# A change to a kernel

A Trainium2 kernel in Tile. Each change is traced through the code before it is run; then its result is given, and at the end why.

## The inputs

From the reference program:

~~~python
kernel_name = 'mk_conv_preact_d2_conv_nchw256_f8a961'
def setup_inputs(seed: int = 0):
    np.random.seed(seed)
    _w = jnp.asarray
    def _rec_inputs():
        import jax
        import jax.numpy as jnp
        _gk = jax.random.key(seed)
        x = -0.0002928 + 1 * jax.random.normal(jax.random.fold_in(_gk, 1), (4, 256, 64, 64), jnp.float32)
        return x
    x = _rec_inputs()
    def _L0_conv_setup():
        import jax, jax.numpy as jnp
        import numpy as np
        from jax import lax
        NUM_HEADS = 8
        HEAD_DIM = 32
        DIM = NUM_HEADS * HEAD_DIM
        SR = 2
        B, H, W = (4, 64, 64)
        key = jax.random.key(seed)
        ks = jax.random.split(key, 6)
        x = jax.random.normal(ks[0], (B, DIM, H, W), dtype=jnp.float32)
        Wq = jax.random.normal(ks[1], (DIM, DIM), dtype=jnp.float32) * (1.0 / np.sqrt(DIM))
        Wk = jax.random.normal(ks[2], (DIM, DIM, SR, SR), dtype=jnp.float32) * (1.0 / np.sqrt(DIM * SR * SR))
        Wv = jax.random.normal(ks[3], (DIM, DIM, SR, SR), dtype=jnp.float32) * (1.0 / np.sqrt(DIM * SR * SR))
        rel_h = jax.random.normal(ks[4], (1, NUM_HEADS, HEAD_DIM, 1, H // SR), dtype=jnp.float32)
        rel_w = jax.random.normal(ks[5], (1, NUM_HEADS, HEAD_DIM, W // SR, 1), dtype=jnp.float32)
        return {'x': x, 'Wq': Wq, 'Wk': Wk, 'Wv': Wv, 'rel_h': rel_h, 'rel_w': rel_w}
    _L0_conv_all = _L0_conv_setup()
    _L0_conv_in = {k: v for k, v in _L0_conv_all.items() if k in ('Wq', 'Wk', 'Wv', 'rel_h', 'rel_w', )}
    del _L0_conv_all
    def _L1_conv_setup():
        import jax, jax.numpy as jnp
        import numpy as np
        from jax import lax
        DIM = 256
        NUM_HEADS = 8
        AREA = 4
        HEAD_DIM = DIM // NUM_HEADS
        def _conv1x1(x, w, b):
            return jnp.einsum('bchw,oc->bohw', x, w) + b[None, :, None, None]
        def _dwconv7(x, w, b):
            y = lax.conv_general_dilated(x, w, window_strides=(1, 1), padding=[(3, 3), (3, 3)], dimension_numbers=('NCHW', 'OIHW', 'NCHW'), feature_group_count=x.shape[1])
            return y + b[None, :, None, None]
        key = jax.random.key(seed)
        ks = jax.random.split(key, 7)
        B, C, H, W = (4, DIM, 64, 64)
        x = jax.random.normal(ks[0], (B, C, H, W), dtype=jnp.float32)
        s = 0.02
        w_qkv = jax.random.normal(ks[1], (3 * C, C), dtype=jnp.float32) * s
        b_qkv = jnp.zeros((3 * C,), dtype=jnp.float32)
        w_pe = jax.random.normal(ks[2], (C, 1, 7, 7), dtype=jnp.float32) * s
        b_pe = jnp.zeros((C,), dtype=jnp.float32)
        w_proj = jax.random.normal(ks[3], (C, C), dtype=jnp.float32) * s
        b_proj = jnp.zeros((C,), dtype=jnp.float32)
        return {'x': x, 'w_qkv': w_qkv, 'b_qkv': b_qkv, 'w_pe': w_pe, 'b_pe': b_pe, 'w_proj': w_proj, 'b_proj': b_proj}
    _L1_conv_all = _L1_conv_setup()
    _L1_conv_in = {k: v for k, v in _L1_conv_all.items() if k in ('w_qkv', 'b_qkv', 'w_pe', 'b_pe', 'w_proj', 'b_proj', )}
    del _L1_conv_all
    return {
        "x": x,
        "L0_conv_Wq": _L0_conv_in["Wq"],
        "L0_conv_Wk": _L0_conv_in["Wk"],
        "L0_conv_Wv": _L0_conv_in["Wv"],
        "L0_conv_rel_h": _L0_conv_in["rel_h"],
        "L0_conv_rel_w": _L0_conv_in["rel_w"],
        "L1_conv_w_qkv": _L1_conv_in["w_qkv"],
        "L1_conv_b_qkv": _L1_conv_in["b_qkv"],
        "L1_conv_w_pe": _L1_conv_in["w_pe"],
        "L1_conv_b_pe": _L1_conv_in["b_pe"],
        "L1_conv_w_proj": _L1_conv_in["w_proj"],
        "L1_conv_b_proj": _L1_conv_in["b_proj"],
    }
~~~

## The kernel

This version passes the check below. Parts that the changes do not touch are left out, as marked.

~~~python
from collections import deque
from contextlib import ExitStack
import concourse.bass as bass
import concourse.tile as tile
from concourse import mybir
from concourse.masks import make_identity
from concourse._compat import with_exitstack
FP = mybir.dt.float32
I32 = mybir.dt.int32
AF = mybir.ActivationFunctionType
ALU = mybir.AluOpType
AX = mybir.AxisListType
P = 128
B, C, HH, WW = 4, 256, 64, 64
N = HH * WW
CT = C // P
NH, HD = 8, 32
NAREA = 4
TA = N // NAREA
RA = HH // NAREA
MK = 1024
NKT = MK // P
CH = 512
NCH = N // CH
RC = CH // WW
HALO = 3
RH = HH // 2
PW = WW + 2 * HALO
RP = RA + 2 * HALO
XP = WW + 8
TY, TX, NY, XT, NP, TC = 16, 2, 4, WW // 2 + 4, 88, 8
BY, BX = 2 * 16 + 5, 2 + 7
NTAP = 49
EPS = 1e-5
# ... lines 35 to 42 stand in the diff
    tc: tile.TileContext,
    x: bass.AP,
    wq0: bass.AP,
    wk0: bass.AP,
    wv0: bass.AP,
    relh: bass.AP,
    relw: bass.AP,
    wqkv: bass.AP,
    bqkv: bass.AP,
    wpe: bass.AP,
    bpe: bass.AP,
    wproj: bass.AP,
    bproj: bass.AP,
    out: bass.AP,
    bad: bass.AP,
):
    nc = tc.nc
    V, S, G, T = nc.vector, nc.scalar, nc.gpsimd, nc.tensor
    const = ctx.enter_context(tc.tile_pool(name="const", bufs=1))
    pool = ctx.enter_context(tc.tile_pool(name="work", bufs=1))
    psum = ctx.enter_context(tc.tile_pool(name="psum", bufs=1, space=bass.MemoryType.PSUM))
    dram = ctx.enter_context(tc.tile_pool(name="dram", bufs=1, space=bass.MemoryType.DRAM))
    xv = x.rearrange("b (t p) n -> b p t n", p=P)
    ov = out.rearrange("b (t p) n -> b p t n", p=P)
    xmid = [[dram.tile([P, CT, CH], FP, name=f"xmid_{b}_{c}") for c in range(NCH)] for b in range(B)]
    vala = [[dram.tile([4, HD, NH, 4 * TX, XT], FP, name=f"vala_{b}_{a}") for a in range(NAREA)] for b in range(B)]
    vals = [dram.tile([HH + 2 * HALO, TX, C, XT], FP, name=f"vals_{b}") for b in range(B)]
    conv = [dram.tile([C, HD, NY, WW // TX], FP, name=f"conv_{b}") for b in range(B)]
    bands = dram.tile([C // TC, BY, BX, TC], FP, name="bands")
    mats = [dram.tile([NP, 2, TY, TX * TC], FP, name=f"mats_{k}") for k in range(C // TC)]
    def chunk_tile(name):
        return pool.tile([P, CT, CH], FP, tag="chunk", name=name, bufs=6)
    def load_chunk(b, c, name):
# ... lines 76 to 82 stand in the diff
    wkv = const.tile([P, 2, CT, 4, C], FP, tag="wkv", name="wkv")
    wk0_sb, wv0_sb = wkv[:, 0], wkv[:, 1]
    wqkv_sb = const.tile([P, CT, 3, C], FP, name="wqkv_sb")
    wp_sb = const.tile([P, CT, C], FP, name="wp_sb")
    nc.sync.dma_start(wk0_sb, wk0.rearrange("(t p) k o -> p t k o", p=P))
    nc.sync.dma_start(wv0_sb, wv0.rearrange("(t p) k o -> p t k o", p=P))
    nc.sync.dma_start(wq0_sb, wq0.rearrange("(t p) o -> p t o", p=P))
    relh_sb = const.tile([P, CT, 32], FP, name="relh_sb")
    relw_sb = const.tile([P, CT, 32], FP, name="relw_sb")
    nc.sync.dma_start(relh_sb, relh.rearrange("(t p) j -> p t j", p=P))
    nc.sync.dma_start(relw_sb, relw.rearrange("(t p) j -> p t j", p=P))
    nc.sync.dma_start(wqkv_sb, wqkv.rearrange("(t p) k o -> p t k o", p=P))
    nc.sync.dma_start(wp_sb, wproj.rearrange("(t p) o -> p t o", p=P))
# ... lines 96 to 107 left out
    G.affine_select(
        out=gmat, in_=gmat, compare_op=ALU.is_ge, fill=0.0, base=7,
        pattern=[[8, P // 8], [0, 8]], channel_multiplier=-1,
    )
    gmat = gmat.rearrange("p g e -> p (g e)")
    neghalf = const.tile([P, CT], FP, name="neghalf")
    G.memset(neghalf, -0.5)
    ones = const.tile([P, HD], FP, name="ones")
    G.memset(ones, 1.0)
    eps = const.tile([P, 1], FP, name="eps")
    G.memset(eps, EPS)
    sums = const.tile([P, 2, len(BLOCKS) * UNITS], FP, name="sums")
    def product(out, lhsT, rhs, start, stop):
# ... lines 121 to 128 stand in the diff
        return psum.tile([P, CH], FP, tag="side", name=name, bufs=1)
    plan = {}
    def at(g, j, f):
        g, j = g + int(j // NKT), int(j % NKT)
        plan.setdefault((g, j), []).append(f)
    side = deque()
    now, last = [-1], len(BLOCKS) * UNITS * NKT
    def task(parts, f, *args):
        side.append([parts, f(*args)])
    def soon_tasks(tasks):
        for n, (parts, f, *args) in enumerate(tasks):
            side.insert(1 + n, [parts, f(*args)])
    def advance():
        side[0][0] -= 1
        next(side[0][1], None)
        if side[0][0] == 0:
            side.popleft()
    def need(made, key):
        while key not in made:
            advance()
        return made[key]
    stats, norms = {}, {}
    def stats_of(key):
        if key not in stats:
            stats[key] = pool.tile([P, CT, NCH, 6], FP, tag="st", name=f"st_{key[0]}{key[1]}", bufs=2)
        return stats[key]
    def plan_norm(key, g, j):
        name = f"{key[0]}{key[1]}"
        made = {}
        def aggregate():
            for tag, cols in (("mv", 2), ("gmean", 1), ("dev", 1), ("gvar", 1)):
                shape = [P, CT, cols] if cols > 1 else [P, CT]
                made[tag] = pool.tile(shape, FP, tag=tag, name=f"{tag}_{name}", bufs=2)
            mv = made["mv"]
            for t in range(CT):
# ... lines 164 to 177 stand in the diff
            shift, rstd = norm[:, 0, :], norm[:, 1, :]
            G.tensor_tensor(rstd, made["gvar"], neghalf, ALU.pow)
            G.tensor_tensor(shift, made["gmean"], rstd, ALU.mult)
            G.tensor_scalar(shift, shift, -1.0, None, ALU.mult)
            norms[key] = shift, rstd
        at(g, j, aggregate)
        at(g, j + 1, means)
        at(g, j + 3, variances)
    def normalize(key, dst, src, t, by_vector=False):
        shift, rstd = norms[key]
        if by_vector:
            V.tensor_scalar(dst, src, rstd[:, t : t + 1], shift[:, t : t + 1], ALU.mult, ALU.add)
            return
        S.activation(dst, src, AF.Identity, bias=shift[:, t : t + 1], scale=rstd[:, t : t + 1])
    qs, ks, vs, atts, dens, avs = {}, {}, {}, {}, {}, {}
    spare = []
    def k_tile(key):
# ... lines 195 to 230 stand in the diff
            return
        den_sb = pool.tile([P, CH], FP, tag="den", name="den_sb", bufs=1)
        few = pool.tile([P, 2, CH // HD], FP, tag="few", name="few", bufs=2)
        rows = dram.tile([4, CH], FP, tag="rows", name=f"rows_{g}", bufs=4)
        S.copy(den_sb, dens.pop(g))
        G.dma_start(rows, den_sb[0:P:HD, :])
        G.dma_start(few[:, 0, :], rows.rearrange("h (q n) -> (h q) n", n=CH // HD))
        made = {}
        def reciprocals():
            rb = made["rb"] = pool.tile([P, CH], FP, tag="rb", name="rb", bufs=1)
            recs = dram.tile([4, CH], FP, tag="recs", name=f"recs_{g}", bufs=4)
            V.reciprocal(few[:, 1, :], few[:, 0, :])
            V.tensor_reduce(sums[:, :, g], few, AX.X, ALU.add)
            G.dma_start(recs.rearrange("h (q n) -> (h q) n", n=CH // HD), few[:, 1, :])
            for h in range(4):
# ... lines 246 to 253 stand in the diff
        return atts[key]
    def plan_a(b, u, prep):
        key = ("A", b)
        early = prep - (5 if b else 0)
        areas = {}
        seen = {}
        def look(c):
            seen[c] = first[c] if b == 0 else load_chunk(b, c, "xs")
        def add_stats(c):
            for t in range(CT):
                V.bn_stats(out=stats_of(key)[:, t, c, :], in_=seen[c][:, t, :])
        taps = {}
        def load(a):
            areas[a] = [first[2 * a + half] if b == 0 else load_chunk(b, 2 * a + half, "xa") for half in range(2)]
        def make_taps(a, n):
# ... lines 269 to 272 left out
            normalize(
                key,
# ... lines 275 to 278 left out
            if n == 7:
                areas.pop(a)
        def make_k(a, qd):
            if "k" not in taps:
                taps["k"] = k_tile(key)
            k, ps = taps["k"], ps_side(f"k0ps_{b}_{a}_{qd}")[:, :256]
# ... lines 285 to 292 left out
            S.copy(k[:, qd, a * 256 : (a + 1) * 256], ps)
            if a == NAREA - 1:
                rows = k[:, qd, :].rearrange("p (i j) -> p i j", j=32)
                V.tensor_add(rows, rows, relh_sb[:, qd : qd + 1, :].to_broadcast([P, 32, 32]))
                V.tensor_add(rows, rows, relw_sb[:, qd, :].unsqueeze(2).to_broadcast([P, 32, 32]))
                if qd == 1:
                    ks[key] = k
        def make_v(a, m):
            if "v" not in taps:
                taps["v"] = v_tile(key)
            v, ps = taps["v"], ps_side(f"v0ps_{b}_{a}_{m}")[:, :C]
# ... lines 304 to 311 left out
            S.copy(v[:, 2 * a + m, :], ps)
            if a == NAREA - 1 and m == 1:
                vs[key] = v
        for c in range(NCH):
            at(early + c // 2, 4 * (c % 2), lambda c=c: look(c))
            at(early + c // 2, 4 * (c % 2) + 3, lambda c=c: add_stats(c))
        plan_norm(key, early + 4 if b != 1 else 0, 1)
        for a in range(NAREA):
            g = prep + (2 + 3.1 * a if b else 6 + 2.2 * a)
            at(0, int(NKT * (g - 1.6)), lambda a=a: load(a))
            for n in range(8):
                at(0, int(NKT * (g - 1.1)) + n, lambda a=a, n=n: make_taps(a, n))
            for n in range(2):
                at(0, int(NKT * (g + 0.6 * n)), lambda a=a, n=n: task(4, make_k, a, n))
                at(0, int(NKT * (g + 0.6 * n + 1.2)), lambda a=a, n=n: task(4, make_v, a, n))
# ... lines 327 to 329 left out
        def norm_chunk(c, t):
            normalize(key, hqs[c][:, t, :], hqs[c][:, t, :], t)
        def make_q(c, qd):
            if qd == 0:
                made_q[c] = pool.tile([P, 2, CH], FP, tag="q", name=f"q0_{b}_{c}", bufs=2)
            hq, ps = hqs[c], ps_side(f"q0ps_{b}_{c}_{qd}")
# ... lines 336 to 341 left out
            S.copy(made_q[c][:, qd, :], ps)
            if qd == 1:
                qs["A", b, c] = made_q.pop(c)
                hqs.pop(c)
# ... lines 346 to 349 left out
        def store_chunk(c):
            xc = xcs.pop(c)
# ... lines 352 to 354 left out
        for c in range(NCH):
# ... lines 356 to 364 left out
        return [
            (
                n % 2,
                lambda n=n: need(qs, ("A", b, n // 2))[:, n % 2, :],
                lambda: need(ks, key),
                lambda: need(vs, key),
                lambda n=n: att_of(("A", b, n // 2)),
            )
            for n in range(UNITS)
        ]
    def plan_b(b, u):
        key = ("B", b)
# ... lines 377 to 381 left out
        def norm(a, t):
            normalize(key, hs[a][:, t, :], hs[a][:, t, :], t)
        kvs, vcs = {}, {}
        def make_k(a, qd, half):
            if qd == 0 and half == 0:
                kvs["k"] = k_tile(("B", b, a))
            k, ps = kvs["k"], ps_side(f"k1ps_{b}_{a}_{qd}_{half}")
# ... lines 389 to 395 left out
            S.activation(
# ... lines 397 to 404 left out
        def make_v(a, n):
            if n == 0:
                kvs["v"] = v_tile(("B", b, a))
            v, vc = kvs["v"], vcs.pop((a, n))
            V.transpose(
                out=v[:, :, 2 * n * HD : 2 * (n + 1) * HD].rearrange("p j (h x) -> p h j x", h=2),
# ... lines 411 to 414 left out
        def make_q(c, qd):
            if qd == 0:
                kvs["q"] = pool.tile([P, 2, CH], FP, tag="q", name=f"q1_{b}_{c}", bufs=2)
            q, ps = kvs["q"], ps_side(f"q1ps_{b}_{c}_{qd}")
# ... lines 419 to 426 left out
            S.activation(q[:, qd, :], ps, AF.Identity, bias=bqkv_sb[:, 0, qd : qd + 1])
# ... lines 428 to 439 left out
        for c in range(NCH):
# ... lines 441 to 458 left out
        def add_conv(c, ts=range(CT)):
            cv, att = rest[c], atts["B", b, c]
            for t in ts:
                V.scalar_tensor_tensor(
                    by_column(cv[:, t, :]), by_column(cv[:, t, :]), bpe_sb[:, t : t + 1],
                    att[:, t, :].rearrange("p (q f) -> p q f", f=TX), ALU.add, ALU.add,
                )
        def project(c, to):
            cv, ps = rest[c], ps_side(f"ops_{b}_{c}_{to}")
            for t in range(CT):
                product(
                    ps, lhsT=wp_sb[:, t, to * P : (to + 1) * P], rhs=cv[:, t, :], start=(t == 0), stop=(t == CT - 1)
# ... lines 471 to 474 left out
            x_to = xm[:, to, :].rearrange("p (q f) -> p q f", f=TX)
            V.scalar_tensor_tensor(x_to, by_column(ps), bproj_sb[:, to : to + 1], x_to, ALU.add, ALU.add)
            if to == 1:
                rest.pop(c)
                nc.sync.dma_start(ov[b][:, :, c * CH : (c + 1) * CH], made_x.pop(c))
        def project_last(c):
            cv, xm, ps = rest[c], made_x[c], [ps_pair("ops")[:, 0, :] for _ in range(CT)]
            for t in range(CT):
                if t == CT - 1:
                    divide(len(units) - 1, units[-1])
                    add_conv(c, [t])
                    for n in range(2):
                        V.tensor_reduce(sums[:, n, len(units) - 1 :], spare[n], AX.X, ALU.add)
                for to in range(CT):
                    product(
# ... lines 490 to 496 stand in the diff
            count = ps_pair("count")[0:1, 0, 0:1]
            T.matmul(count, lhsT=least, rhs=ones[:, 0:1], start=True, stop=True)
            for to in range(CT):
                x_to = xm[:, to, :].rearrange("p (q f) -> p q f", f=TX)
                V.scalar_tensor_tensor(x_to, by_column(ps[to]), bproj_sb[:, to : to + 1], x_to, ALU.add, ALU.add)
                nc.sync.dma_start(ov[b][:, to, c * CH : (c + 1) * CH], xm[:, to, :])
                if to == 0:
                    V.tensor_scalar(bad, count, -1.0, float(P), ALU.mult, ALU.add)
        for c in range(NCH):
            g, j = u + 2 * c + 3, 5
            if b == B - 1 and c == NCH - 1:
                for t in range(CT):
                    at(g - 2, 2 + t, lambda c=c, t=t: load_rest(c, t))
# ... lines 510 to 512 left out
                continue
# ... lines 514 to 517 left out
            at(g, j + 2, lambda c=c: soon_tasks([(2, project, c, to) for to in range(CT)]))
        return [
# ... lines 520 to 526 left out
            for n in range(UNITS)
        ]
    def plan_zeros(g):
        def zeros():
            width = vals[0][0].rearrange("f c x -> (f c x)").shape[0] // P
            zero = pool.tile([P, max(3 * width, BY * BX * C // P)], FP, tag="rows", name="zero", bufs=2)
# ... lines 533 to 535 left out
            for b in range(B):
                for lo, hi in ((0, HALO), (HALO + HH, HH + 2 * HALO)):
                    nc.sync.dma_start(
                        vals[b][lo:hi].rearrange("r f c x -> (r f c x)").rearrange("(p n) -> p n", p=P),
                        zero[:, : (hi - lo) * width],
# ... lines 541 to 550 left out
        def matrices(k, dcs):
# ... lines 552 to 563 left out
            if TX + 5 in dcs:
                nc.sync.dma_start(mats[k], made.pop(k))
# ... lines 566 to 571 left out
    def plan_values(b, c, start):
# ... lines 573 to 578 left out
        def values(t):
# ... lines 580 to 583 left out
            ps = ps_side(f"vals_ps_{b}_{c}_{t}")
# ... lines 585 to 591 left out
            S.activation(
# ... lines 593 to 609 left out
        when = int(start * NKT)
# ... lines 611 to 616 left out
    shares = deque((b, k) for b in range(B) for k in range(C // TC))
    def load_share(must):
# ... lines 619 to 621 left out
        for c in range(NCH):
            if must:
                need(stored, (b, c))
            elif (b, c) not in stored:
                return
        shares.popleft()
        row, size = C * XT, TC * XT
# ... lines 629 to 633 left out
        else:
            band = pool.tile([NP, 2, TY, TX * TC], FP, tag="band", name=f"band_{b}_{k}", bufs=2)
            xs = pool.tile([NP, 2, NY, TC, XT], FP, tag="rows", name=f"rows_{b}_{k}", bufs=2)
# ... lines 637 to 647 left out
    def convolve(b, n):
        size = NY * WW // TX
        ps = ps_side(f"conv_ps_{b}_{n}")
        for k in range(2):
            band, xs = loaded.pop((b, 2 * n + k))
            for i in range(2):
                for half in range(2):
                    for m in range(4):
                        T.matmul(
                            ps[HD * m : HD * m + HD, (2 * k + i) * size : (2 * k + i + 1) * size].rearrange(
# ... lines 658 to 666 left out
        S.copy(out.rearrange("p i y -> p (i y)"), ps)
# ... lines 668 to 672 left out
    def plan_conv(b, n, start):
        when = int(start * NKT)
        room = 3 if b else 2
        for _ in range(room if n == 0 else 0):
            at(0, when - 8, lambda: len(loaded) < room and load_share(True))
        at(0, when, lambda: task(2, convolve, b, n))
    units = []
    for i, (layer, b) in enumerate(BLOCKS):
        u = i * UNITS
        if layer == "A":
            units += plan_a(b, u, u - UNITS)
            plan_norm(("B", b), u + UNITS + 1, 7)
        else:
            units += plan_b(b, u)
    plan_zeros(2)
    for b in range(B):
        for c in range(NCH):
# ... lines 690 to 698 stand in the diff
    for g, j in sorted(k for k in plan if k[0] < 0):
        do(g, j)
        while side:
            advance()
    engines = mybir.EngineType
# ... lines 704 to 753 stand in the diff
@with_exitstack
def general_path(
    ctx: ExitStack,
    tc: tile.TileContext,
    x: bass.AP,
    wq0: bass.AP,
    wk0: bass.AP,
    wv0: bass.AP,
    relh: bass.AP,
    relw: bass.AP,
    wqkv: bass.AP,
    bqkv: bass.AP,
    wpe: bass.AP,
# ... lines 767 to 770 left out
):
    nc = tc.nc
    V, S, G, T = nc.vector, nc.scalar, nc.gpsimd, nc.tensor
    const = ctx.enter_context(tc.tile_pool(name="gconst", bufs=1))
    pool = ctx.enter_context(tc.tile_pool(name="gwork", bufs=1))
    psum = ctx.enter_context(tc.tile_pool(name="gpsum", bufs=1, space=bass.MemoryType.PSUM))
    xv = x.rearrange("b (t p) n -> b p t n", p=P)
    ov = out.rearrange("b (t p) n -> b p t n", p=P)
    def load_x(b):
        tiles = []
        for a in range(NAREA):
            xt = pool.tile([P, CT, TA], FP, tag="x", name=f"x_{a}", bufs=5)
            nc.sync.dma_start(xt, xv[bass.ds(b, 1)].rearrange("o p t n -> p (o t) n")[:, :, a * TA : (a + 1) * TA])
            tiles.append(xt)
# ... lines 785 to 790 left out
    S.dma_start(wk0_sb, wk0.rearrange("(t p) k o -> p t k o", p=P))
    S.dma_start(wv0_sb, wv0.rearrange("(t p) k o -> p t k o", p=P))
    S.dma_start(wq0_sb, wq0.rearrange("(t p) o -> p t o", p=P))
    relh_sb = const.tile([P, CT, 32], FP, name="relh_sb")
    relw_sb = const.tile([P, CT, 32], FP, name="relw_sb")
    S.dma_start(relh_sb, relh.rearrange("(t p) j -> p t j", p=P))
    S.dma_start(relw_sb, relw.rearrange("(t p) j -> p t j", p=P))
# ... lines 798 to 826 left out
    def ps_small(name):
        return psum.tile([P, CH], FP, tag="m", name=name, bufs=1)
    def ps_wide(name):
        return psum.tile([P, 2, CH], FP, tag="s", name=name, bufs=3)
# ... lines 831 to 834 left out
    T.matmul(bv_ps[:, :C], lhsT=ones_row, rhs=bv_row, start=True, stop=True)
# ... lines 836 to 841 left out
    def group_stats(st, name):
# ... lines 843 to 845 left out
        mean_ps = ps_small(f"gm_{name}")
        T.matmul(mean_ps[:, :CT], lhsT=gmat, rhs=mv[:, :, 0], start=True, stop=True)
# ... lines 848 to 853 left out
        var_ps = ps_small(f"gv_{name}")
        T.matmul(var_ps[:, :CT], lhsT=gmat, rhs=dev, start=True, stop=True)
# ... lines 856 to 860 left out
    def normed(xtiles, mean, rstd, r0, r1, name):
        h = pool.tile([P, CT, RP * WW], FP, tag="h", name=f"h_{name}", bufs=2)
        for a in range(NAREA):
            lo, hi = max(r0, a * RA), min(r1, (a + 1) * RA)
            if lo < hi:
                for t in range(CT):
                    V.tensor_scalar(
                        h[:, t, (lo - r0) * WW : (hi - r0) * WW],
                        xtiles[a][:, t, (lo - a * RA) * WW : (hi - a * RA) * WW],
# ... lines 870 to 873 left out
    def pair_tiles(tag, cols, bufs, name):
        return [pool.tile([P, cols], FP, tag=tag, name=f"{name}_{s}", bufs=bufs) for s in range(2)]
    def k_tiles(name):
        tiles = pair_tiles("k", MK, 6, name)
# ... lines 878 to 881 left out
    def v_tile(name):
        v = pool.tile([P, NKT, NH // 2, 3, HD], FP, tag="v", name=name, bufs=2)
        for kt in range(NKT):
            G.memset(v[:, kt, :, 1, :], 1.0)
        return v
    def by_head_pairs(ap):
        return ap.rearrange("p (g e d) -> p g e d", e=2, d=HD)
    def spread_heads(tiles, cols, ps, bias):
        for i in range(4):
            dst = tiles[i % 2][64 * (i // 2) : 64 * (i // 2) + 32, cols]
            rows = slice(32 * i, 32 * i + 32)
            if bias is None:
                (S.copy if i < 2 else V.tensor_copy)(dst, ps[rows, :])
            elif i < 2:
                S.activation(dst, ps[rows, :], AF.Identity, bias=bias[rows, :])
            else:
                V.tensor_scalar_add(dst, ps[rows, :], bias[rows, :])
    def project_heads(tiles, cols, w, h, hcols, bias, name, wide=False):
        ps = ps_any(name, wide)
        for t in range(CT):
            T.matmul(ps, lhsT=w[:, t, :], rhs=h[:, t, hcols], start=(t == 0), stop=(t == CT - 1))
        spread_heads(tiles, cols, ps, bias)
    def max_item(u, n):
        qt, half = n // 2, n % 2
# ... lines 906 to 908 left out
        for i in range(2):
            T.matmul(
# ... lines 911 to 918 left out
        V.tensor_reduce(u.nm, u.mx, AX.X, ALU.max, negate=True)
    def max_rows(u):
        ps = ps_small("nm_rows")
        for i in range(2):
            r = 32 + 64 * i
            for qt in range(4):
                T.matmul(
# ... lines 926 to 928 left out
            S.copy(u.q[r : r + 1, :], ps[r : r + 1, :])
    def probs(u, kt):
        s = ps_wide("s_exp")
        for i in range(2):
            rows = slice(64 * i, 64 * i + 33)
            T.matmul(
                s[:, i, :], lhsT=u.k[rows, kt * P : (kt + 1) * P], rhs=u.q[rows, :],
# ... lines 936 to 938 left out
        S.activation(p, s, AF.Exp, scale=SCALE)
        return p
    def weighted(u, av, kt, p):
        for i in range(2):
            T.matmul(
                av[64 * i : 64 * i + 64, :], lhsT=u.v[:, kt, 2 * u.qd + i, u.s : u.s + 2, :],
                rhs=p[:, i, :], start=(kt == 0), stop=(kt == NKT - 1),
            )
    def divide(u, av):
        rc = pool.tile([P, CH], FP, tag="rc", name="rc", bufs=2)
        for i in range(2):
            o = slice(64 * i + 32 * u.s, 64 * i + 32 * u.s + 32)
            d = slice(64 * i + 32 - 32 * u.s, 64 * i + 64 - 32 * u.s)
            V.reciprocal(rc[o, :], av[d, :])
            row = 32 * (u.s + 2 * i)
            V.tensor_mul(u.att[row : row + 32, u.qd, :], av[o, :], rc[o, :])
    def attend(groups, side):
        units = [PairUnit(g, g % 2, s) for g in range(len(groups)) for s in range(2)]
        def open_unit(u):
            q, k, u.v_of, u.att_of = groups[u.group]()
            u.q, u.k = q[u.s], k[u.s]
        open_unit(units[0])
        for n in range(8):
            max_item(units[0], n)
        max_join(units[0])
        max_rows(units[0])
        for ui, u in enumerate(units):
            nx = units[ui + 1] if ui + 1 < len(units) else None
            u.v, u.att = u.v_of(), u.att_of()
            av = psum.tile([P, CH], FP, tag="av", name="av", bufs=1)
            todo = side.get(ui, [])
            done = 0
            before = None
            for j in range(NKT):
                p = probs(u, j)
                if nx is not None:
# ... lines 975 to 982 left out
                if before is not None:
                    weighted(u, av, j - 1, before)
                before = p
                upto = (len(todo) * (j + 1)) // NKT
                for f in todo[done:upto]:
                    f()
                done = upto
            weighted(u, av, NKT - 1, before)
            divide(u, av)
    def att_tile(name):
        return pool.tile([P, CT, CH], FP, tag="att", name=name, bufs=3)
    def layer0(b, xs):
# ... lines 995 to 1001 left out
        for a in range(NAREA):
# ... lines 1003 to 1011 left out
            for qd in range(2):
                ps = ps_any(f"k0ps_{a}_{qd}", True)[:, :256]
                for n in range(8):
                    t, u, w = n // 4, n // 2 % 2, n % 2
                    T.matmul(
# ... lines 1017 to 1022 left out
                for i in range(4):
                    rows = slice(32 * i, 32 * i + 32)
                    dst = ks[qd][i % 2][64 * (i // 2) : 64 * (i // 2) + 32, a * 256 : (a + 1) * 256]
                    V.tensor_add(
                        dst.rearrange("p (i j) -> p i j", j=32), kp[rows],
                        relw_sb[rows, qd, 8 * a : 8 * a + 8].unsqueeze(2).to_broadcast([32, 8, 32]),
                    )
            for m in range(2):
                ps = ps_any(f"v0ps_{a}_{m}", True)[:, :C]
                for n in range(8):
                    t, u, w = n // 4, n // 2 % 2, n % 2
                    T.matmul(
# ... lines 1035 to 1037 left out
                S.copy(v[:, 2 * a + m, :, 0::2, :], by_head_pairs(ps))
# ... lines 1039 to 1042 left out
        def make_q(g, wide=False):
            c, qd = g // 2, g % 2
            qs[g] = pair_tiles("q", CH, 4, f"q0_{g}")
            project_heads(
                qs[g], slice(0, CH), wq0_sb[:, :, qd * P : (qd + 1) * P], hs[c // 2],
                slice((c % 2) * CH, (c % 2 + 1) * CH), None, f"q0ps_{g}", wide,
# ... lines 1049 to 1053 left out
        def add_residual(c):
            a, half = c // 2, c % 2
            xc = xs[a][:, :, half * CH : (half + 1) * CH]
            G.tensor_tensor(xc, xc, atts[c], ALU.add)
# ... lines 1058 to 1063 left out
        side = {u: [] for u in range(2 * ngroups)}
        for a in range(1, NAREA):
            side[8 * a - 4].append(lambda a=a: make_h(a))
        for g in range(1, ngroups):
            side[2 * g - 2].append(lambda g=g: make_q(g))
        for c in range(7):
            side[4 * c + 4].append(lambda c=c: add_residual(c))
            side[4 * c + 5].append(lambda c=c: finish(c))
        make_h(0)
        make_q(0, True)
        attend(groups, side)
# ... lines 1075 to 1077 left out
    def layer1(b, xs, st):
        mean, rstd = group_stats(st, f"1")
        hs, qs, ks, vs, atts, pads, accs = {}, {}, {}, {}, {}, {}, {}
# ... lines 1081 to 1084 left out
        def own(a, c0, n):
            off = (a * RA - rows_of(a)[0]) * WW + c0
            return slice(off, off + n)
        def make_q(g, wide=False):
            a, half, qd = g // 4, g // 2 % 2, g % 2
            qs[g] = pair_tiles("q", CH, 4, f"q1_{g}")
            project_heads(
                qs[g], slice(0, CH), wqkv_sb[:, :, 0, qd * P : (qd + 1) * P], hs[a],
                own(a, half * CH, CH), bqkv_sb[:, 0, qd : qd + 1], f"q1ps_{g}", wide,
            )
        def make_k(a, qd, half, wide=False):
            if half == 0:
                ks[a, qd] = k_tiles(f"k1_{a}_{qd}")
            project_heads(
                ks[a, qd], slice(half * CH, (half + 1) * CH), wqkv_sb[:, :, 1, qd * P : (qd + 1) * P],
# ... lines 1100 to 1102 left out
        def make_v(a, m, wide=False):
# ... lines 1104 to 1106 left out
            for n in range(2):
                for t in range(CT):
                    T.matmul(
# ... lines 1110 to 1117 left out
        def make_pad(a, t):
# ... lines 1119 to 1122 left out
            for lo in range(r0, r1, 8):
                hi = min(lo + 8, r1)
                n = (hi - lo) * WW
                ps = ps_small(f"pad_ps_{a}_{t}_{lo}")
                for tt in range(CT):
                    T.matmul(
                        ps[:, :n], lhsT=wqkv_sb[:, tt, 2, t * P : (t + 1) * P],
                        rhs=hs[a][:, tt, (lo - r0) * WW : (hi - r0) * WW],
                        start=(tt == 0), stop=(tt == CT - 1),
                    )
                at = lo - (a * RA - HALO)
                S.activation(
                    pad[:, at : at + hi - lo, HALO : HALO + WW],
# ... lines 1136 to 1138 left out
        def tap(a, n):
            dy, dx = n // 7, n % 7
            if n == 0:
                for t in range(CT):
                    accs[a, t] = pool.tile([P, TA], FP, tag=f"acc{t}", name=f"acc_{a}_{t}", bufs=1)
            src = [pads[a, t][:, dy : dy + RA, dx : dx + WW] for t in range(CT)]
            acc = [accs[a, t].rearrange("p (r w) -> p r w", w=WW) for t in range(CT)]
            w = [wpe_sb[:, t, n : n + 1] for t in range(CT)]
            if n == 0:
                V.tensor_scalar(acc[0], src[0], w[0], bpe_sb[:, 0:1], ALU.mult, ALU.add)
                S.activation(acc[1], src[1], AF.Identity, bias=bpe_sb[:, 1:2], scale=w[1])
                return
            V.scalar_tensor_tensor(acc[0], src[0], w[0], acc[0], ALU.mult, ALU.add)
            tmp = pool.tile([P, TA], FP, tag="tmp", name="tmp", bufs=2)
            S.activation(tmp.rearrange("p (r w) -> p r w", w=WW), src[1], AF.Copy, scale=w[1])
            G.tensor_tensor(accs[a, 1], accs[a, 1], tmp, ALU.add)
# ... lines 1155 to 1158 left out
        def finish(a, half):
            cols = slice(half * CH, (half + 1) * CH)
            for t in range(CT):
                acc = accs[a, t][:, cols]
                G.tensor_tensor(acc, acc, atts[2 * a + half][:, t, :], ALU.add)
            o = att_tile(f"o_{a}_{half}")
            for to in range(CT):
                ps = ps_small(f"ops_{a}_{half}_{to}")
                for t in range(CT):
                    T.matmul(
                        ps, lhsT=wp_sb[:, t, to * P : (to + 1) * P], rhs=accs[a, t][:, cols],
                        start=(t == 0), stop=(t == CT - 1),
                    )
                V.scalar_tensor_tensor(
                    o[:, to, :], ps, bproj_sb[:, to : to + 1], xs[a][:, to, cols], ALU.add, ALU.add
# ... lines 1174 to 1184 left out
        side = {u: [] for u in range(2 * ngroups)}
        for a in range(NAREA):
            u0 = 8 * a
            if a > 0:
                side[u0 - 4].append(lambda a=a: make_h(a))
                for half in range(2):
                    side[u0 - 3].append(lambda a=a, half=half: make_k(a, 0, half))
                for m in range(4):
                    side[u0 - 2 + m // 2].append(lambda a=a, m=m: make_v(a, m))
                for half in range(2):
                    side[u0 - 1 + half].append(lambda a=a, half=half: finish(a - 1, half))
            for half in range(2):
                side[u0].append(lambda a=a, half=half: make_k(a, 1, half))
        for g in range(1, ngroups):
            side[2 * g - 2].append(lambda g=g: make_q(g))
        for a in range(NAREA):
            u0 = 8 * a
            for t in range(CT):
                side[u0 + 1].append(lambda a=a, t=t: make_pad(a, t))
            for n in range(49):
                side[u0 + 2 + n // 10].append(lambda a=a, n=n: tap(a, n))
        make_h(0)
        for half in range(2):
# ... lines 1208 to 1211 left out
        attend(groups, side)
        for half in range(2):
# ... lines 1214 to 1217 left out
def two_attention_layers(tc: tile.TileContext, *args: bass.AP):
    nc = tc.nc
    with tc.tile_pool(name="verdict", bufs=1) as pool:
# ... lines 1221 to 1230 left out
):
# ... lines 1232 to 1234 left out
    given = {
        "x": np.asarray(x).reshape(B, C, N),
        "wq0": np.asarray(L0_conv_Wq).T,
# ... lines 1238 to 1241 left out
        "wqkv": np.asarray(L1_conv_w_qkv).reshape(NH, 3, HD, C).transpose(3, 1, 0, 2).reshape(C, 3, C),
        "bqkv": np.asarray(L1_conv_b_qkv).reshape(NH, 3, HD).transpose(1, 0, 2).reshape(3, C),
        "wpe": np.asarray(L1_conv_w_pe).reshape(C, 49),
        "bpe": np.asarray(L1_conv_b_pe),
        "wproj": np.asarray(L1_conv_w_proj).T,
# ... lines 1247 to 1250 left out
    args = [
        nc.dram_tensor(f"in_{k}", v.shape, mybir.dt.from_np(v.dtype), kind="ExternalInput").ap()
        for k, v in given.items()
    ]
    args.append(nc.dram_tensor("out_0", (B, C, N), FP, kind="ExternalOutput").ap())
# ... lines 1256 to 1259 left out
~~~

## The check

Each version is built for the chip and then run in the instruction-level simulator with its race detector on. The run must end, and the outputs must be finite and agree with the reference within bounds. A version can fail by a data race, a semaphore race, a deadlock, NaN or inf, wrong values, a read of memory that it has not written, or a refusal by the build. The simulator fills memory that was never written with NaN and refuses most reads of bytes that still belong to an earlier tile. Tile gives a tile its slot at its first write; tiles of one tag take their slots in the order in which the code first writes them, while other ready work may be reordered; a deadlock over slots is found when the kernel is built.

## Change 1, to the kernel above

~~~diff
--- before.py
+++ after.py
@@ -35,8 +35,10 @@
 SCALE = HD ** -0.5
 MAX_STEPS = [[0, 1], [2, 3], [4], [5], [6], [7], [], []]
 LIMIT = 1e25
+PB = 6
 BLOCKS = [("A", b) for b in range(B)] + [("B", b) for b in range(B)]
 UNITS = 2 * NCH
+PHASES = -(-2 * len(BLOCKS) * UNITS * NKT // 3)
 @with_exitstack
 def direct_path(
     ctx: ExitStack,
@@ -76,7 +78,9 @@
         xc = chunk_tile(f"{name}_{b}_{c}")
         nc.sync.dma_start(xc, xv[b][:, :, c * CH : (c + 1) * CH])
         return xc
-    first = [pool.tile([P, CT, CH], FP, tag="p", name=f"first_{c}", bufs=10) for c in range(NCH)]
+    first = [pool.tile([P, CT, CH], FP, tag="p", name=f"first_{c}", bufs=PB) for c in range(PB)]
+    rest_of_first = pool.tile([P, 4, CH], FP, tag="acc", name="first", bufs=2)
+    first += [rest_of_first[:, :2, :], rest_of_first[:, 2:, :]]
     for c in range(NCH):
         nc.sync.dma_start(first[c], xv[0][:, :, c * CH : (c + 1) * CH])
     wq0_sb = const.tile([P, CT, C], FP, name="wq0_sb")
@@ -121,8 +125,12 @@
         for i in range(4):
             cols = slice(HD * i, HD * i + HD)
             T.matmul(out[cols, :], lhsT=lhsT[:, cols], rhs=rhs, start=start, stop=stop)
+    def ps_banks(n, name):
+        return psum.tile([P, 2, CH], FP, tag=f"s{n}", name=name, bufs=1)
+    turn = [0]
     def ps_pair(name):
-        return psum.tile([P, 2, CH], FP, tag="s", name=name, bufs=3)
+        turn[0] += 1
+        return ps_banks(turn[0] % 3, name)
     def ps_side(name):
         if now[0] < 0:
             return ps_pair(name)[:, 0, :]
@@ -164,14 +172,14 @@
                 V.bn_aggr(out=mv[:, t, :], in_=stats[key][:, t].rearrange("p c s -> p (c s)"))
         def means():
             mv, mean, dev = made["mv"], made["gmean"], made["dev"]
-            ps = ps_pair(f"gm_{name}")[:, 0, :CT]
+            ps = ps_side(f"gm_{name}")[:, :CT]
             T.matmul(ps, lhsT=gmat, rhs=mv[:, :, 0], start=True, stop=True)
             S.copy(mean, ps)
             V.tensor_sub(dev, mv[:, :, 0], mean)
             V.tensor_mul(dev, dev, dev)
             V.tensor_add(dev, dev, mv[:, :, 1])
         def variances():
-            ps = ps_pair(f"gv_{name}")[:, 0, :CT]
+            ps = ps_side(f"gv_{name}")[:, :CT]
             T.matmul(ps, lhsT=gmat, rhs=made["dev"], start=True, stop=True)
             S.activation(made["gvar"], ps, AF.Identity, bias=eps)
             norm = pool.tile([P, 2, CT], FP, tag="norm", name=f"norm_{name}", bufs=8)
@@ -195,36 +203,93 @@
         return pool.tile([P, 2, MK], FP, tag="k", name="k_" + "_".join(map(str, key)), bufs=2)
     def v_tile(key):
         return pool.tile([P, NKT, C], FP, tag="v", name="v_" + "_".join(map(str, key)), bufs=2)
-    def scores(unit, j):
-        q, k = unit[1](), unit[2]()
-        p = [pool.tile([P, 2, CH], FP, tag="p", name="p", bufs=10) for _ in range(2)]
-        pairs = [ps_pair("s"), ps_pair("s")]
+    HC = CH // 2
+    accs, made_p = {}, {}
+    def acc_of(g):
+        if g not in accs:
+            accs[g] = pool.tile([P, 4, CH], FP, tag="acc", name="acc", bufs=2)
+        return accs[g]
+    def pair_of(h):
+        return slice(2 * (h % 2), 2 * (h % 2) + 2)
+    def acc_half(g, u):
+        return acc_of(g).rearrange("p (l b) (u n) -> p u b l n", l=2, u=2)[:, u]
+    def parts_of(f):
+        full, half = (3 * f + 1) // 2, (3 * f // 2 + 1, 0) if f % 2 == 0 else (3 * f // 2, 1)
+        return (full if full < last else None), (half if half[0] < last else None)
+    def score_product(out, s, h, cols):
+        g, j = divmod(s, NKT)
+        rows, unit = slice(HD * h, HD * h + HD), units[g]
+        return T.matmul(
+            out, lhsT=unit[2]()[rows, unit[0], j * P : (j + 1) * P], rhs=unit[1]()[rows, cols], start=True, stop=True
+        )
+    def scores(f):
+        full, half = parts_of(f)
+        a, b, c = [ps_banks(n, "s") for n in ((0, 1, 2) if f % 2 == 0 else (0, 2, 1))]
+        every = slice(0, CH)
+        swap = 0 if half is None else 1 - half[1]
+        def half_product(h, more=0):
+            if half is None:
+                return
+            u, to = half[1], (h + swap) % 2
+            lo, hi = HC * u - (more if u else 0), HC * u + HC + (0 if u else more)
+            at_bank = HC * to - (more if u else 0)
+            score_product(c[:, h // 2, at_bank : at_bank + hi - lo], half[0], h, slice(lo, hi))
+        for h in (1, 3):
+            half_product(h, 1)
+        for h in (0, 2, 1, 3):
+            score_product((a, b)[h % 2][:, h // 2, :], full, h, every)
+        for h in (0, 2):
+            half_product(h)
+        def exp_full(n):
+            g, j = divmod(full, NKT)
+            if j == 0:
+                p = acc_of(g)[:, pair_of(n), :]
+            else:
+                p = pool.tile([P, 2, CH], FP, tag="p", name="p", bufs=PB)
+            made_p[full, n] = p
+            S.activation(p, (a, b)[n], AF.Exp, scale=SCALE)
+        def exp_half():
+            if half is None:
+                return
+            (g, j), u = divmod(half[0], NKT), half[1]
+            if j == 0:
+                p = acc_half(g, u)
+            else:
+                p = pool.tile([P, 2, CH], FP, tag="p", name="p", bufs=PB).rearrange("p b (l n) -> p b l n", l=2)
+            made_p[half[0], 2 + u] = p
+            S.activation(p, c.rearrange("p b (l n) -> p b l n", l=2), AF.Exp, scale=SCALE)
+        return [lambda: exp_full(0), lambda: exp_full(1), exp_half]
+    def weighted(s, av, u=None):
+        g, j = divmod(s, NKT)
+        unit, v = units[g], units[g][3]()
         for h in range(4):
-            rows = slice(HD * h, HD * h + HD)
+            if u is None:
+                out, rhs = av[HD * h : HD * h + HD, :], made_p[s, h % 2][:, h // 2, :]
+            else:
+                out = av[HD * h : HD * h + HD, HC * u : HC * u + HC]
+                rhs = made_p[s, 2 + u][:, h // 2, h % 2, :]
             T.matmul(
-                pairs[h // 2][:, h % 2, :], lhsT=k[rows, unit[0], j * P : (j + 1) * P], rhs=q[rows, :],
-                start=True, stop=True,
-            )
-        exps = [lambda i=i: S.activation(p[i], pairs[i], AF.Exp, scale=SCALE) for i in range(2)]
-        return p, exps
-    def weighted(unit, j, p, av):
-        v = unit[3]()
-        for h in range(4):
-            T.matmul(
-                av[HD * h : HD * h + HD, :], lhsT=v[:, j, unit[0] * P + HD * h : unit[0] * P + HD * h + HD],
-                rhs=p[h // 2][:, h % 2, :], start=(j == 0), stop=(j == NKT - 1),
-            )
-    def divisors(g, *ps):
-        dens[g] = ps_pair("den")[:, 0, :]
-        for n, p in enumerate(ps):
+                out, lhsT=v[:, j, unit[0] * P + HD * h : unit[0] * P + HD * h + HD], rhs=rhs,
+                start=(j == 0 and not u), stop=(j == NKT - 1), skip_group_check=True,
+            )
+    def add_up(s, n):
+        g = s // NKT
+        p, acc = made_p[s, n], acc_of(g)
+        to = acc[:, pair_of(n), :] if n < 2 else acc_half(g, n - 2)
+        V.tensor_add(to, to, p)
+    def divisors(g, *extra):
+        dens[g] = ps_side("den") if g < len(units) - 1 else ps_pair("den")[:, 0, :]
+        acc = accs.pop(g)
+        sets = [lambda h: acc[:, 2 * (h % 2) + h // 2, :]] + [lambda h: made_p[s, h % 2][:, h // 2, :] for s in extra]
+        for n, p in enumerate(sets):
             for h in range(4):
                 T.matmul(
-                    dens[g][HD * h : HD * h + HD, :], lhsT=ones, rhs=p[h // 2][:, h % 2, :],
-                    start=(n == 0), stop=(n == len(ps) - 1),
+                    dens[g][HD * h : HD * h + HD, :], lhsT=ones, rhs=p(h),
+                    start=(n == 0), stop=(n == len(sets) - 1),
                 )
     def divide(g, unit):
         if g == len(units) - 1:
-            rb = pool.tile([P, CH], FP, tag="p", name="rb", bufs=10)
+            rb = pool.tile([P, CH], FP, tag="p", name="rb", bufs=PB)
             V.reciprocal(rb, dens[g])
             V.tensor_mul(unit[4]()[:, unit[0], :], avs.pop(g), rb)
             spare.extend((dens.pop(g), rb))
@@ -246,8 +311,8 @@
                 G.dma_start(rb[HD * h : HD * h + HD, :], recs[h : h + 1, :].to_broadcast([HD, CH]))
         def multiply():
             V.tensor_mul(unit[4]()[:, unit[0], :], avs.pop(g), made["rb"])
-        at(g + 1, 7 if g < len(units) - 2 else 4, reciprocals)
-        at(g + 2, 4 if g < len(units) - 2 else 0, multiply)
+        at(*((g + 2, 0) if g < len(units) - 2 else (g + 1, 6)), reciprocals)
+        at(g + 2, 5 if g < len(units) - 2 else 0, multiply)
     def att_of(key):
         if key not in atts:
             atts[key] = pool.tile([P, CT, CH], FP, tag="att", name="att_" + "_".join(map(str, key)), bufs=1)
@@ -490,7 +555,7 @@
                         ps[to], lhsT=wp_sb[:, t, to * P : (to + 1) * P], rhs=cv[:, t, :],
                         start=(t == 0), stop=(t == CT - 1),
                     )
-            within = pool.tile([P, 2 * len(units)], FP, tag="p", name="within", bufs=10)
+            within = pool.tile([P, 2 * len(units)], FP, tag="p", name="within", bufs=PB)
             V.tensor_scalar(within, sums.rearrange("p k g -> p (k g)"), LIMIT, None, ALU.is_le)
             least = pool.tile([P, 1], FP, tag="least", name="least", bufs=1)
             V.tensor_reduce(least, within, AX.X, ALU.min)
@@ -690,9 +755,6 @@
             plan_values(b, c, (17.8, 42, 54.5, 67)[b] + (2.0, 1.5, 1.3, 2.2)[b] * c)
         for n in range(C // 16):
             plan_conv(b, n, (36, 58, 75.5, 93.5)[b] + (1.36, 1.06, 1.1, 1.1)[b] * n)
-    later = {}
-    def soon(steps, f):
-        later.setdefault(now[0] + steps, []).append(f)
     def do(g, j):
         for f in plan.pop((g, j), []):
             f()
@@ -704,50 +766,82 @@
     ctx.enter_context(
         tc.manual_schedule(engines={engines.PE, engines.Activation, engines.DVE, engines.Pool, engines.SP})
     )
-    def sum_up(g, j, ps):
-        if j == NKT - 1 and g == len(units) - 1:
-            soon(2, lambda: divisors(g, ps[0], ps[j]))
-            return
-        for i in range(2):
-            if j:
-                soon(1, lambda i=i: V.tensor_add(ps[0][i], ps[0][i], ps[j][i]))
-        if j == NKT - 1:
-            soon(3, lambda: divisors(g, ps[0]))
-            soon(3, lambda: divide(g, units[g]))
-    now[0] = 0
-    before = None
-    while now[0] < last or plan or later or side:
-        g, j = divmod(now[0], NKT)
-        if now[0] < last:
-            if j == 0:
-                ps = {}
-            ps[j], exps = scores(units[g], j)
-            exps[0]()
-        for f in later.pop(now[0], []):
-            f()
-        if before is not None:
-            weighted(*before)
-            if j == 0:
-                avs[g - 1] = pool.tile([P, CH], FP, tag="av", name="av_sb", bufs=2)
-                S.copy(avs[g - 1], before[3])
-        if now[0] < last:
-            exps[1]()
-        do(g, j)
+    final = len(units) - 1
+    av_of, weights_left, sums_left, opened = {}, {}, {}, set()
+    to_add, to_divide = deque(), deque()
+    def accumulate(s, u):
+        g = s // NKT
+        if g not in weights_left:
+            av_of[g] = psum.tile([P, CH], FP, tag="av", name="av", bufs=1)
+            weights_left[g] = 2 * NKT
+        weighted(s, av_of[g], u)
+        weights_left[g] -= 2 if u is None else 1
+        if weights_left[g] <= 2 * (NKT - 1):
+            opened.add(g)
+    def evict(g):
+        if weights_left[g] == 0 and g in av_of:
+            avs[g] = pool.tile([P, CH], FP, tag="av", name="av_sb", bufs=2)
+            S.copy(avs[g], av_of.pop(g))
+    def add_ready():
+        for _ in range(len(to_add)):
+            s, n = to_add.popleft()
+            g = s // NKT
+            if s % NKT and g not in opened:
+                to_add.append((s, n))
+                continue
+            if s % NKT and s != last - 1:
+                add_up(s, n)
+            sums_left[g] = sums_left.get(g, 2 * NKT) - 1
+            if sums_left[g] == 0:
+                to_divide.append(g)
+    def side_parts(budget):
+        mine, done = side[0] if side else None, 0
+        while done < budget and side and side[0] is mine:
+            advance()
+            done += 1
+    f = step = 0
+    before = []
+    while f < PHASES or before or plan or side or to_add or to_divide:
+        now[0] = step
+        exps = scores(f) if f < PHASES else [lambda: None] * 3
+        exps[0]()
+        due = bool(to_divide)
+        add_ready()
+        due = bool(to_divide) if f >= PHASES else due
+        cut = next((n for n in range(1, len(before)) if before[n][0] // NKT != before[0][0] // NKT), 0)
+        for s, u in before[:cut]:
+            accumulate(s, u)
+        exps[1]()
+        if cut:
+            evict(before[0][0] // NKT)
+        exps[2]()
+        while step < -(-3 * (f + 1) // 2):
+            do(*divmod(step, NKT))
+            step += 1
         waiting = sum(n for n, _ in side)
-        for n in range((waiting > 0) + (waiting > 7) + (waiting > 14) - (j == 2)):
-            if n and side[0] is not task_now:
-                break
-            task_now = side[0]
-            advance()
-            if not side:
-                break
-        before = None
-        if now[0] < last:
-            if j == 0:
-                av = psum.tile([P, CH], FP, tag="av", name="av", bufs=1)
-            sum_up(g, j, ps)
-            before = units[g], j, ps[j], av
-        now[0] += 1
+        whole = side[0][0] if side else 0
+        if due:
+            g = to_divide.popleft()
+            divisors(g, *([last - 1] if g == final else []))
+            if g < final:
+                divide(g, units[g])
+        else:
+            side_parts(2)
+        for s, u in before[cut:]:
+            accumulate(s, u)
+        add_ready()
+        if due:
+            side_parts(4)
+        elif whole > 2 or waiting > 7:
+            side_parts(2)
+        if before:
+            evict(before[-1][0] // NKT)
+        before = []
+        if f < PHASES:
+            full, half = parts_of(f)
+            before = sorted(([half] if half else []) + [(full, None)], key=lambda b: b[0])
+            to_add.extend((s, n) for s, u in before for n in ((0, 1) if u is None else (2 + u,)))
+        f += 1
 class PairUnit:
     def __init__(self, group, qd, s):
         self.group, self.qd, self.s = group, qd, s
~~~

### Trace

1. Hunks in order.
 - Constants: `PB = 6`, `PHASES`.
 - `first`: six tiles of tag "p", plus two views of one tag "acc" tile.
 - PSUM: tag "s" with 3 buffers becomes `s0`, `s1`, `s2` with one buffer each; `ps_pair` rotates among them.
 - `means` and `variances` take `ps_side`.
 - `scores`, `weighted` and `divisors` are rewritten around full steps, half steps and an `acc` tile; `add_up` is new.
 - `reciprocals` and `multiply` are planned at other times; `within` and `rb` use `PB`.
 - `later`/`soon` go, and the main loop becomes a loop over phases with `to_add`, `to_divide`, `accumulate` and `evict`.

2. Space. Old tag "p": 10 × 2 × 512 × 4 = 40960 bytes per partition. New: 6 × 4096 = 24576 plus "acc" 2 × 8192 = 16384, again 40960. PSUM: three tags of two banks are 6, plus "av" 1 and "side" 1, so 8 banks. Both match the old totals.

3. Phase arithmetic. `last` = 8 × 16 × 8 = 1024 and `PHASES` = ceil(2048/3) = 683. f=0: full 0, half (1,0). f=1: full 2, half (1,1). f=2: full 3, half (4,0). f=3: full 5, half (4,1). f=681: full 1022, half (1021,1). f=682: full 1023, and half 1024 is rejected, so None. Every step is covered exactly once, steps 1 mod 3 in two halves. In f=682 the `c` tile is never written and so needs no slot.

4. Is accumulation into `av` right when j==0 is a half step? Step 16 is split over f=10, `before` = [(15,None),(16,0)], and f=11, [(16,1),(17,None)]. `start=(j == 0 and not u)` is true for (16,0) and clears the bits of the whole bank in each written quadrant. (16,1) has start False on clear bits and overwrites columns 256 to 511, then 17 accumulates. The Trainium skill (PSUM page) states exactly this overwrite. The order `sorted(..., key=b[0])` keeps it sound.

5. Is `av` released before the next group's first write? At f=5, `before` becomes [(7,1),(8,None)], processed at f=6 with cut=1: `accumulate(7,1)` brings `weights_left[0]` from 1 to 0, `evict(0)` copies it out, then step 8 takes the new tile. With no cut, the final `evict(before[-1][0] // NKT)` does it. This closes.

6. Can an add enter `acc` before the weighted product has read the j=0 probabilities there? `if s % NKT and g not in opened` defers it, and `opened` needs `weights_left <= 14`, which is both halves or the full j=0 step. Closed.

7. "p" slots: at most two full tiles and one half tile per phase. Phase f's three are read by `accumulate` and `add_up` during f+1, whose second `add_ready()` follows all accumulates. Phase f+2 writes afterwards, so two phases need six slots. `s == last - 1` is held for `divisors`, after the final exps. Closed.

8. PE writes to one bank from different row tiles. For half (1,0), `half_product(1, 1)` and `half_product(0)` both go to `c[:, 0]` from row groups 32 and 0. Between them four full products are issued. Full h=0 takes 512 columns in row group 0, ahead of half h=0, while half h=1 streams 257, so the first is past its stream. The one-column overlap also makes the two writes overlap in bytes. The Trainium skill (PSUM page) warns that row tiles in one bank are left to software. Whether the builder adds a wait for the overlap is not shown, so this stays a possible race only.

9. Bounds and leftovers of that overlap. u=0: `swap = 1 - 0 = 1`, h=1 has `to = 0`, `lo, hi = 0, 257`, bank columns 0..256; h=0 has `to = 1`, bank columns 256..511, and overwrites column 256. u=1: `swap = 0`, h=1 has `to = 1`, `at_bank = 255`, queries 255..511; h=0 has `to = 0`, columns 0..255, and overwrites column 255. No write leaves the bank, and every column ends with its intended score.

10. Which head lies where when it is read? For u=0 the bank half l=0 holds head 1 (bank 0) or head 3 (bank 1), and l=1 holds head 0 or head 2. `exp_half` copies the order unchanged: `S.activation(p, c.rearrange("p b (l n) -> p b l n", l=2), ...)`, and `p` is an unswapped view too, both for a "p" tile and for `acc_half`. `weighted` then reads `made_p[s, 2 + u][:, h // 2, h % 2, :]`. For h=0, u=0 that is bank 0, l=0, which is head 1's probabilities. For h=1 it is l=1, head 0's. Nothing in the reader contains `swap`. For u=1 the placement is `h % 2` and matches.

11. Does the denominator cancel it? Full steps put head h at `acc` index 2*(h%2)+h//2. `acc_half` splits index as `(l b)`, that is 2*l+b, so u=0 adds head 1's values into head 0's slot, and vice versa. `divisors` reads `acc[:, 2 * (h % 2) + h // 2, :]`. The numerator and denominator are swapped consistently with each other, but head 0's queries in columns 0..255 of each chunk use head 1's weights for every key block with s mod 3 = 1. The first case is s=1 in group 0: key block 1, 128 of 1024 keys. Since 8 is not a multiple of 3, each unit has two or three such blocks.

12. Size of the effect. The result stays positive and finite, so the `LIMIT` verdict does not divert to `general_path`. About a third of the keys, for half of all queries and all heads, get another head's softmax weights, in both layers. Heads have independent random q and k, so those weights are unrelated, and the attention output changes by a sizeable share of its own size. It is added to the residual and carried through the second layer.

13. "side" has one buffer, and `divisors`, `means` and `variances` now take it. Could a four-part task be half done there? `side_parts(2)` followed by a second one when `whole > 2` finishes a four-part task. If a two-part head is followed by a four-part task with `waiting > 7`, the second call leaves that task with two parts open. A `due` phase next would write `den` before the open tile is finished, on the same in-order PE queue: a slot cycle. Whether that combination of queue and phase occurs depends on task plans that are left out. It is a possible deadlock, not established.

14. `reciprocals` moves to (g+2, 0), after `divisors` and `divide` have written `rows` and `few`; `multiply` at (g+2, 5) follows. `avs` has two buffers: `av_sb` of g+2 is first written after step 8(g+3)-1, later than that multiply. Closed.

15. Weighing. The head swap for u=0 halves is certain on every schedule and gives finite wrong attention. The slot cycle of step 13 would be met earlier, at the build, but rests on unseen plans; the row-tile race of step 8 is likewise only possible. The forecast is wrong values.

Verdict before the run: it gives wrong values (chance of passing: 5 in 100).

### Result

The version failed with a data race.

~~~text
PsumBankConflict: PSUM bank conflict (core 0): PE WRITE(s_890) and the earlier PE WRITE(s_890) both use PSUM bank 2, partitions 0-31, and nothing orders them: the earlier instruction is PE instruction #531 and engine PE is only synchronized with PE instructions through #530. PSUM collision: two Tensor Engine matmuls from different row tiles (stationary operands at SBUF partitions 32 and 0, tiling mode 32x128) write the same PSUM bank quadrant (partitions 0-127 and 0-127) without ordering. The PE array runs different row tiles of one tiling mode concurrently; on trn2 this is NRT error 1004 (PSUM_COLLISION) at 4 or more fp32 columns per matmul and silently wrong sums at 1-2 columns.
Prior Instruction I-891 :  PE Matmult wait:S[Activation_49]>=50 out=[dt.float32@s_890_set:[[1024, 128], [1, 257]]] in=[dt.float32@q0_0_0_861_set+32768:[[1024, 32], [1, 257]], dt.float32@k_A_0_249_set+65664:[[2048, 32], [1, 128]]] start_tensor_calc=True stop_tensor_calc=True tile_size=(32, 128) tile_position=(32, 0) 
Current Instruction I-897 :  PE Matmult out=[dt.float32@s_890_set+256:[[1024, 128], [1, 256]]] in=[dt.float32@q0_0_0_861_set:[[1024, 32], [1, 256]], dt.float32@k_A_0_249_set+128:[[2048, 32], [1, 128]]] start_tensor_calc=True stop_tensor_calc=True tile_size=(32, 128) tile_position=(0, 0) 
~~~

## Trying a fix

Step 8 holds: I-891 is `half_product(1, 1)` (row tile 32, 257 columns), I-897 `half_product(0)` (row tile 0, from column 256), both on bank 2; their overlap orders nothing beyond #530. One cure is to give each bank one row tile. Splitting by heads, not queries, supplies it and removes step 10's swap.

~~~diff
--- before.py
+++ after.py
@@ -204,5 +204,4 @@
     def v_tile(key):
         return pool.tile([P, NKT, C], FP, tag="v", name="v_" + "_".join(map(str, key)), bufs=2)
-    HC = CH // 2
     accs, made_p = {}, {}
     def acc_of(g):
@@ -212,6 +211,4 @@
     def pair_of(h):
         return slice(2 * (h % 2), 2 * (h % 2) + 2)
-    def acc_half(g, u):
-        return acc_of(g).rearrange("p (l b) (u n) -> p u b l n", l=2, u=2)[:, u]
     def parts_of(f):
         full, half = (3 * f + 1) // 2, (3 * f // 2 + 1, 0) if f % 2 == 0 else (3 * f // 2, 1)
@@ -227,18 +224,9 @@
         a, b, c = [ps_banks(n, "s") for n in ((0, 1, 2) if f % 2 == 0 else (0, 2, 1))]
         every = slice(0, CH)
-        swap = 0 if half is None else 1 - half[1]
-        def half_product(h, more=0):
-            if half is None:
-                return
-            u, to = half[1], (h + swap) % 2
-            lo, hi = HC * u - (more if u else 0), HC * u + HC + (0 if u else more)
-            at_bank = HC * to - (more if u else 0)
-            score_product(c[:, h // 2, at_bank : at_bank + hi - lo], half[0], h, slice(lo, hi))
-        for h in (1, 3):
-            half_product(h, 1)
+        if half is not None:
+            for h in (half[1], half[1] + 2):
+                score_product(c[:, h // 2, :], half[0], h, every)
         for h in (0, 2, 1, 3):
             score_product((a, b)[h % 2][:, h // 2, :], full, h, every)
-        for h in (0, 2):
-            half_product(h)
         def exp_full(n):
             g, j = divmod(full, NKT)
@@ -254,27 +242,23 @@
             (g, j), u = divmod(half[0], NKT), half[1]
             if j == 0:
-                p = acc_half(g, u)
+                p = acc_of(g)[:, pair_of(u), :]
             else:
-                p = pool.tile([P, 2, CH], FP, tag="p", name="p", bufs=PB).rearrange("p b (l n) -> p b l n", l=2)
-            made_p[half[0], 2 + u] = p
-            S.activation(p, c.rearrange("p b (l n) -> p b l n", l=2), AF.Exp, scale=SCALE)
+                p = pool.tile([P, 2, CH], FP, tag="p", name="p", bufs=PB)
+            made_p[half[0], u] = p
+            S.activation(p, c, AF.Exp, scale=SCALE)
         return [lambda: exp_full(0), lambda: exp_full(1), exp_half]
     def weighted(s, av, u=None):
         g, j = divmod(s, NKT)
         unit, v = units[g], units[g][3]()
-        for h in range(4):
-            if u is None:
-                out, rhs = av[HD * h : HD * h + HD, :], made_p[s, h % 2][:, h // 2, :]
-            else:
-                out = av[HD * h : HD * h + HD, HC * u : HC * u + HC]
-                rhs = made_p[s, 2 + u][:, h // 2, h % 2, :]
+        for h in range(4) if u is None else (u, u + 2):
+            out, rhs = av[HD * h : HD * h + HD, :], made_p[s, h % 2][:, h // 2, :]
             T.matmul(
                 out, lhsT=v[:, j, unit[0] * P + HD * h : unit[0] * P + HD * h + HD], rhs=rhs,
-                start=(j == 0 and not u), stop=(j == NKT - 1), skip_group_check=True,
+                start=(j == 0), stop=(j == NKT - 1), skip_group_check=True,
             )
     def add_up(s, n):
         g = s // NKT
         p, acc = made_p[s, n], acc_of(g)
-        to = acc[:, pair_of(n), :] if n < 2 else acc_half(g, n - 2)
+        to = acc[:, pair_of(n), :]
         V.tensor_add(to, to, p)
     def divisors(g, *extra):
@@ -841,5 +825,5 @@
             full, half = parts_of(f)
             before = sorted(([half] if half else []) + [(full, None)], key=lambda b: b[0])
-            to_add.extend((s, n) for s, u in before for n in ((0, 1) if u is None else (2 + u,)))
+            to_add.extend((s, n) for s, u in before for n in ((0, 1) if u is None else (u,)))
         f += 1
 class PairUnit:
~~~

Every score bank now receives one head, hence one row tile, between two exp reads. Heads u and u + 2 use separate `av` quadrants, so `start=(j == 0)` clears only their own bits. Tile sizes, slot counts, phase counts and task order stay as in the version that built. A later race or wrong value that the early stop hid remains the main risk, since much of the task code is left out. Chance of passing: 83 in 100.

The patched version read memory that it had not written, or went out of bounds.

~~~text
RuntimeError: Attempt to read data for sbuf tensor att_A_0_0_1399 (id: 116) accessed memory that's partially uninitialized
~~~

### A second try, on top of the first

The run shows the PSUM conflict gone; the read of `att_A_0_0` that it hid now shows. That tile is chunk 0 of `("A", 0)`, filled by the `multiply` of units 0 and 1. `divide(1, ...)` plans unit 1's for (3, 5), where the kernel before the change had (3, 4). `do` runs one list per step in append order, and consumers were appended while planning, before `divide` runs. `plan_b` prints its consumer base as `g, j = u + 2 * c + 3, 5`, the very step of the second unit's `multiply`; `plan_a` likely uses the same step in left-out lines. The reader is then issued ahead of half `unit[0] = 1`, so no dependency makes it wait. The change's 5 is the fault; 4 restores writer before reader for both layers, and `reciprocals` at (g + 2, 0) can stay.

~~~diff
--- before.py
+++ after.py
@@ -297,5 +297,5 @@
             V.tensor_mul(unit[4]()[:, unit[0], :], avs.pop(g), made["rb"])
         at(*((g + 2, 0) if g < len(units) - 2 else (g + 1, 6)), reciprocals)
-        at(g + 2, 5 if g < len(units) - 2 else 0, multiply)
+        at(g + 2, 4 if g < len(units) - 2 else 0, multiply)
     def att_of(key):
         if key not in atts:
~~~

Step 4 precedes the printed consumer step 5 and still follows `reciprocals` at step 0, so `made["rb"]` exists and both halves of each `att` tile are written before their reader is issued. The slots of `avs` and the single `rb` are freed earlier: both are read one step sooner. The remaining risk is a consumer in left-out lines that relies on tasks the new phase loop runs later, or a later race that this early stop hid. Chance of passing: 82 in 100.

The patched version passed the check.

The passing run confirms both repairs together; the patched version was not run on a chip. The patch cures the faults: each score bank gets one row tile, and `multiply` is planned before step 5. It gives up the split of half steps by queries, now by heads, and the change's 5 for `multiply`. The reader of `att_A_0_0` in `plan_a` was a guess at left-out lines, marked "likely". Dropping `swap` was not tested alone.

## Why change 1 failed

The rule that decides the first fault is on the PSUM page of the Trainium skill: different row tiles must not write one bank × quadrant at once, and software must order them. The kernel before change 1 gave each head its own bank: `pairs[h // 2][:, h % 2, :]`.

Harm on a chip is unclear. Unordered row tiles can collide. Here, though, the full head 0 product of 512 columns sits ahead of the half product of head 0 in the same row tile, and the TensorE page has matmuls start and end in program order, so the writes probably miss each other. This was not run.

The second fault turns on program order. Tile makes a read wait only for writes issued before it, and `do` issues the functions of one step in the order in which `at` appended them. A function that is planned at run time therefore comes after those already planned for its step, and must land on an earlier step than a reader that was planned before the loop and is issued by `do` itself. The old step 4 for `multiply` kept it ahead of readers at step 5.

The trace in hindsight. Step 8 found the right pair of writes, then lost it: "so the first is past its stream" is an argument from timing, which is not an ordering. "Whether the builder adds a wait for the overlap is not shown" was also wrong to leave open. Tile gives two TensorE instructions that write one tile queue order only, which does not cover different row tiles of one tiling mode in one bank quadrant. The printed `half_product` calls have no wait between them, so the report was certain at f=0. Step 15 ranked it as only possible.

Step 14 closed too early. It compared `multiply` with `reciprocals` and with the next writer of `avs`, but not with the readers of the `att` tile that `multiply` fills. The printed `g, j = u + 2 * c + 3, 5` in `plan_b` was the hint.

Steps 10 and 11 name a further fault that the code bears out: the writer uses `(h + swap) % 2` and the reader uses `h % 2`. The patched version has no `swap`. Its effect on the outputs was not run, since the conflict stopped the run first.

Step 13's slot cycle did not arise: the failing version built, and the patched version keeps the order of side tasks in that loop.

To carry over. When a change lets matmuls from different row tiles of one tiling mode write the same quadrant of one PSUM bank, look for a wait that covers the earlier matmul's completion, directly or through another engine, or an explicit drain between them; overlapping bytes, queue order or long products in between do not count as ordering. When it moves a write to another planned step, check that each reader is still issued after it.
